# A change to a kernel

A Trainium2 kernel in raw Bass. Each change is traced through the code before it is run; then its result is given, and at the end why.

## The inputs

The reference program's inputs, by name, type and shape:

~~~text
L0_attn_a_x: float32 [1, 2048, 128]
L0_attn_a_W_K: float32 [16, 64, 128]
L0_attn_a_W_Q: float32 [16, 64, 128]
L0_attn_a_W_V: float32 [16, 64, 128]
L0_attn_a_W_O: float32 [128, 1024]
L0_attn_b_w_qkv: float32 [384, 128]
L0_attn_b_b_qkv: float32 [384]
L0_attn_b_w_out: float32 [128, 128]
L0_attn_b_b_out: float32 [128]
L0_ffn_w_red: float32 [128, 16]
L0_ffn_wg: float32 [8, 16]
L0_ffn_w1: float32 [8, 128, 512]
L0_ffn_b1: float32 [8, 512]
L0_ffn_w2: float32 [8, 512, 128]
L0_ffn_b2: float32 [8, 128]
~~~

## The kernel

This version passes the check below. Parts that the changes do not touch are left out, as marked.

~~~python
from contextlib import ExitStack
import concourse.bass as bass
from concourse import mybir
F32 = mybir.dt.float32
F32R = mybir.dt.float32r
BF16 = mybir.dt.bfloat16
I32 = mybir.dt.int32
U32 = mybir.dt.uint32
ALU = mybir.AluOpType
ACT = mybir.ActivationFunctionType
AX = mybir.AxisListType
P = 128
BANK = 512
MASKED = -1e30
LN_EPS = 1e-5
class Shapes:
    def __init__(self, x, w_k, w_g, w_1):
        self.T, self.D = x.shape[1], x.shape[2]
        self.H, self.DH = w_k.shape[0], w_k.shape[1]
        self.NT = self.T // P
        self.NC = self.T // BANK
        self.TPC = BANK // P
        self.PAIRS = self.H * self.DH // P
        self.HL = 16
        self.E, self.GD = w_g.shape
        self.FCH = w_1.shape[2] // P
        self.SLOTS = -(-(self.NT + self.E - 1) // 4) * 4
def make_identity(pool, tile, done, ready):
    pool.memset(tile, 0.0).then_inc(done, 1)
    pool.wait_ge(done, 1)
    pool.affine_select(out=tile, in_=tile, compare_op=ALU.not_equal, fill=1.0, base=0,
                       pattern=[[-1, P]], channel_multiplier=1).then_inc(ready, 1)
def attention(nc, shp, keep, x_in, w_k, w_q, w_v, w_o, fetch):
    T, D, DH, NT, NC, TPC, PAIRS = shp.T, shp.D, shp.DH, shp.NT, shp.NC, shp.TPC, shp.PAIRS
    x, ident = keep["x"], keep["ident"]
    SCALE = float(DH) ** -0.5
    RING = 5
    STEPS = NT // 2
    UNITS = 4 * STEPS
    SLOTS = 8
    def row(u):
        return u // 4 * 2 + u % 4 // 2
    def chunks(u):
        return row(u) // TPC + 1
    def width(u, c):
        return min(BANK, (row(u) + 1) * P - c * BANK)
    first_chunk = [sum(chunks(b) for b in range(u)) for u in range(UNITS + 1)]
    N_SC = first_chunk[UNITS]
    first_group = [j * (j + 1) // 2 for j in range(STEPS + 1)]
    N_GR = first_group[STEPS]
    N_PJ = 2 * NC
    N_V = NC
    def back_of(j):
        items = []
        for g in range(j + 1):
            items += [("turn", j, 0, g), ("turn", j, 1, g)]
            if g:
                items += [("value", j, g - 1, 0), ("value", j, g - 1, 1)]
        return items + [("value", j, j, 0), ("value", j, j, 1)]
    def spread(items, slots, skip):
        n = slots - skip
        return [[]] * skip + [items[len(items) * i // n:len(items) * (i + 1) // n] for i in range(n)]
    def exp_slot(c, ne):
        return max(c - 1, 0)
    def issue_order(projections):
        order, dealt = [], []
        for w in range(UNITS + 1):
# ... lines 68 to 73 left out
            for k in range(max(ns, ne)):
                if k < ns:
                    order.append(("score", w, k))
                if k == 0 and w % 4 == 1 and w > 4:
                    order.append(("sums", w // 4 - 1))
                    if w > 8:
                        order += [("out", w // 4 - 2), ("add", w // 4 - 2)]
                order += dealt.pop(0) if dealt else []
                order += [("exp", w - 1, c) for c in range(ne) if exp_slot(c, ne) == k]
        j = STEPS - 1
        order += [("sums", j), ("out", j - 1), ("add", j - 1)]
        if not projections:
            return order + back_of(j) + [("out", j), ("add", j)]
        for i, items in enumerate(spread(back_of(j), N_PJ, 0)):
# ... lines 88 to 92 left out
    with ExitStack() as ctx:
        def sb(name, shape, dt=F32):
            return ctx.enter_context(nc.sbuf_tensor("at_" + name, shape, dt))
        sems = []
        def sem(name):
            sems.append(nc.alloc_semaphore("at_" + name))
            return sems[-1]
        ps = [ctx.enter_context(nc.psum_tensor(f"at_ps{i}", [P, BANK], F32)) for i in range(8)]
# ... lines 101 to 139 left out
        N_SET = 4 * PAIRS // TPC + NC
        FIRST_MANY = next(u for u in range(UNITS) if chunks(u) > 1)
        N_CMAX = N_SC - first_chunk[FIRST_MANY]
        FIRST_SUMS = FIRST_MANY // 4
        N_RSUM = STEPS - FIRST_SUMS
        with nc.Block() as block:
            @block.sync
            def _(sp):
                sp.dma_start(x[:, :, :], x_in[0].rearrange("(t p) d -> p t d", p=P)).then_inc(s_xin, 16)
                for i, (n, w) in enumerate((("q", w_q), ("k", w_k), ("v", w_v))):
                    sp.dma_start(wnat[n], w.rearrange("h f d -> (h f) d").rearrange("(a p) d -> p a d", p=P)).then_inc(s_win[i], 16)
                sp.dma_start(wnat_o, w_o).then_inc(s_win[3], 16)
                fetch(sp)
            @block.gpsimd
            def _(pool):
                pool.sem_inc(s_probT[0], 1)
                pool.sem_inc(s_probT[1], 1)
                pool.sem_inc(s_acc2, 1)
                make_identity(pool, ident[:, :], s_c0, s_const)
                make_identity(pool, identb[:, :], s_c1, s_const)
                pool.memset(maskb[:, :], 0.0).then_inc(s_c2, 1)
                pool.wait_ge(s_c2, 1)
                pool.affine_select(out=maskb[:, :], in_=maskb[:, :], compare_op=ALU.is_ge, fill=MASKED, base=0,
                                   pattern=[[-1, P]], channel_multiplier=1).then_inc(s_const, 1)
                pool.memset(wo_bd[:, :, :, :], 0.0).then_inc(s_const, 1)
                pool.wait_ge(s_setcp, N_SET - NC)
                def projection_weights(pair):
                    for fix, n in ((wk_fix, "k"), (wq_fix, "q")):
                        last = pool.tensor_copy(fix[:, :], wT[n][:, bass.ds(pair, 1), :].rearrange("d a f -> d (a f)"))
                    last.then_inc(s_wfix, 1)
                projection_weights(0)
                with pool.Fori(0, PAIRS - 1) as pair:
                    pool.wait_ge(s_proj, N_PJ * (pair + 1))
                    projection_weights(pair + 1)
            @block.vector
            def _(dve):
# ... lines 176 to 187 left out
                def run(items, pair, made):
                    for it in items:
                        if it[0] == "score":
# ... lines 191 to 198 left out
                            if c == chunks(u) - 1:
                                dve.wait_ge(s_cmax, N_CMAX * pair + k + 1 - first_chunk[FIRST_MANY])
                                dve.tensor_reduce(nmax[:, u % SLOTS:u % SLOTS + 1], cmax[:, u % SLOTS, 0:c + 1], AX.X, ALU.max,
                                                  negate=True).then_inc(s_nmax, 1)
                        elif it[0] == "turn" and it[2] == 1:
                            _, j, h, g = it
                            n, w = first_group[j] + g, (4 if g < j else 3) * P
                            dve.wait_ge(s_turn[1], N_GR * pair + n + 1)
                            dve.tensor_copy(probT[1][n % 2][:, 0:w], turn_ps[1][:, 0:w]).then_inc(s_probT[1], 1)
                        elif it[0] == "sums":
                            j = it[1]
                            n, k = chunks(4 * j), j % 2
# ... lines 211 to 216 left out
                            dve.reciprocal(rinv[:, k, :], rsum[:, k, :]).then_inc(s_rinv, 1)
                        elif it[0] == "add":
                            j = it[1]
                            dve.wait_ge(s_rinv, STEPS * pair + j + 1)
                            dve.wait_ge(s_o, STEPS * pair + j + 1)
                            for h, done in enumerate((s_acc1, s_acc2)):
# ... lines 223 to 228 left out
                                last.then_inc(done, 1)
                        elif it[0] == "project":
                            kind, c = divmod(it[1], NC)
                            cols = slice(c * BANK, (c + 1) * BANK)
# ... lines 233 to 249 left out
            def _(act):
                act.wait_ge(s_aggr, NT)
                act.activation(rstd[:, :], mv[:, :, 1], ACT.Sqrt, bias=keep["eps"][:, 0:1]).then_inc(s_std, 1)
                W_GROUPS = PAIRS // TPC
# ... lines 254 to 256 left out
                for i in range(N_SET):
                    act.wait_ge(s_setT, i + 1)
                    if i < 3 * W_GROUPS:
                        last = act.activation(dst[i], ps[i % 8][:, :], ACT.Copy)
                    elif i < 4 * W_GROUPS:
                        pairs = slice(TPC * (i - 3 * W_GROUPS), TPC * (i - 3 * W_GROUPS + 1))
                        for h in range(2):
# ... lines 264 to 270 left out
                def run(items, pair, made):
                    for it in items:
                        if it[0] == "exp":
# ... lines 274 to 279 left out
                            act.activation(prob[j % 2][u % 4][:, c * BANK:c * BANK + w], ring[k % RING][:, 0:w], ACT.Exp,
                                           bias=nmax[:, u % SLOTS:u % SLOTS + 1],
                                           accum_out=esum[:, j % 2, u % 4, c:c + 1]).then_inc(s_exp, 1)
                        elif it[0] == "turn" and it[2] == 0:
                            _, j, h, g = it
                            n, w = first_group[j] + g, (4 if g < j else 3) * P
                            act.wait_ge(s_turn[0], N_GR * pair + n + 1)
                            act.activation(probT[0][n % 2][:, 0:w], turn_ps[0][:, 0:w], ACT.Copy).then_inc(s_probT[0], 1)
                        elif it[0] == "value" and it[2] == it[1] and it[3] == 1:
                            j = it[1]
                            act.wait_ge(s_z, STEPS * pair + j + 1)
                            act.activation(zT[j % 2][:, :], z_ps, ACT.Copy).then_inc(s_zT, 1)
                        elif it[0] == "project":
                            kind, c = divmod(it[1], NC)
                            cols = slice(c * BANK, (c + 1) * BANK)
# ... lines 295 to 303 left out
                            last.then_inc(s_hi, 1)
                        elif it[0] == "vproject":
                            m = it[1]
                            act.wait_ge(s_vproj, N_V * made + m + 1)
# ... lines 308 to 314 left out
            def _(pe):
# ... lines 316 to 330 left out
                def free_bank(use, pair, made):
                    before = use - RING
                    if before < 0:
                        uses, made = N_SC + N_PJ + N_V, made - 1
                        before = max(u for u in range(uses) if u % RING == use % RING)
                    if before >= N_SC + N_PJ:
                        pe.wait_ge(s_v, N_V * made + before - N_SC - N_PJ + 1)
                    elif before >= N_SC:
                        pe.wait_ge(s_lo, N_PJ * made + before - N_SC + 1)
                    else:
                        pe.wait_ge(s_exp, N_SC * pair + before + 1)
                def run(items, pair, made, first):
                    for it in items:
                        if it[0] == "score":
# ... lines 345 to 356 left out
                            last.then_inc(s_score, 1)
                        elif it[0] == "turn":
                            _, j, h, g = it
                            n = first_group[j] + g
# ... lines 361 to 367 left out
                            last.then_inc(s_turn[h], 1)
                        elif it[0] == "value":
                            _, j, g, b = it
                            n, t = first_group[j] + g, 2 * g + b
# ... lines 372 to 384 left out
                            if last_tile:
                                last.then_inc(s_z, 1)
                        elif it[0] == "out":
                            j = it[1]
                            pe.wait_ge(s_zT, STEPS * pair + j + 1)
# ... lines 390 to 393 left out
                            last.then_inc(s_o, 1)
                        elif it[0] == "project":
                            i = it[1]
                            kind, c = divmod(i, NC)
                            if i == 0:
                                pe.wait_ge(s_wfix, made + 1)
                            if not first or i >= RING:
                                free_bank(N_SC + i, pair, made)
                            pe.matmul(ring[(N_SC + i) % RING][:, :], (wk_fix, wq_fix)[kind][:, :], xnT[:, c * BANK:(c + 1) * BANK],
                                      start=True, stop=True).then_inc(s_proj, 1)
                        elif it[0] == "vproject":
                            m = it[1]
                            free_bank(N_SC + N_PJ + m, pair, made)
# ... lines 407 to 418 left out
def layernorm_steps(keep, shp, stats, mv, rstd, s_stat, s_aggr, s_std, s_rstd):
    x = keep["x"]
    def on_vector(dve):
        for t in range(shp.NT):
            dve.bn_stats(stats[:, t, :], x[:, t, :]).then_inc(s_stat, 1)
        for t in range(shp.NT):
            dve.wait_ge(s_stat, t + 1)
            dve.bn_aggr(mv[:, t, :], stats[:, t, :]).then_inc(s_aggr, 1)
        dve.wait_ge(s_std, 1)
        dve.reciprocal(rstd[:, :], rstd[:, :]).then_inc(s_rstd, 1)
        dve.wait_ge(s_rstd, 1)
    def on_scalar(act):
        act.wait_ge(s_aggr, shp.NT)
        act.activation(rstd[:, :], mv[:, :, 1], ACT.Sqrt, bias=keep["eps"][:, 0:1]).then_inc(s_std, 1)
    return on_vector, on_scalar
def skewed(eng, tiles, ring, offsets, emit):
    deepest = max(offsets.values())
    head = -(-(deepest + ring) // ring) * ring
    def peeled(steps):
        for n in steps:
            for stage, off in offsets.items():
                if 0 <= n - off < tiles:
                    emit(stage, 0, n - off)
    peeled(range(head))
    with eng.Fori(head // ring, tiles // ring) as turn:
        for phase in range(ring):
            for stage, off in offsets.items():
                emit(stage, turn, phase - off)
    peeled(range(tiles, tiles + deepest))
def static_tile(turn, c):
    return c if isinstance(turn, int) else None
def ffn(nc, shp, keep, tag, w_red, w_g, scratch_in, scratch_out):
    T, D, NT, NC, TPC = shp.T, shp.D, shp.NT, shp.NC, shp.TPC
    E, GD, FCH, SLOTS = shp.E, shp.GD, shp.FCH, shp.SLOTS
    x, ident, wall = keep["x"], keep["ident"], keep["wall"]
    W1, W2, B1, B2 = keep["wall_cols"]
    WCOLS = keep["wall"].shape[2]
    U = 4
    with ExitStack() as ctx:
        def sb(name, shape, dt=F32):
            return ctx.enter_context(nc.sbuf_tensor(tag + name, shape, dt))
        sems = []
        def sem(name):
            sems.append(nc.alloc_semaphore(tag + name))
            return sems[-1]
        ps = [ctx.enter_context(nc.psum_tensor(f"{tag}ps{i}", [P, BANK], F32)) for i in range(8)]
# ... lines 465 to 499 left out
        def by_tile(ap):
            return ap.rearrange("p e t -> p t e")
        with nc.Block() as block:
            @block.sync
            def _(sp):
                sp.dma_start(wred[:, :], w_red).then_inc(s_gin, 16)
                sp.dma_start(wg[:, :], w_g).then_inc(s_wg, 16)
                sp.wait_ge(s_scat, 16 * NT)
                def emit(stage, turn, c):
                    s, k, n = U * turn + c, c % U, turn + c // U
                    if stage == "load":
                        if static_tile(turn, c) is None or c >= U:
                            sp.wait_ge(s_xsTp, s - U + 1)
                        sp.dma_start(xs[k][:, :], scratch_in[bass.ds(s * P, P), :]).then_inc(s_xs[k], 16)
                    else:
                        sp.wait_ge(s_ys, s + 1)
                        sp.dma_start(scratch_out[bass.ds(s * P, P), :], ys[k][:, :]).then_inc(s_store[k], 16)
                skewed(sp, SLOTS, U, {"load": 0, "store": U}, emit)
                for k in range(U):
                    sp.wait_ge(s_store[k], 16 * (SLOTS // U))
            @block.gpsimd
            def _(pool):
                pool.wait_ge(keep["s_scratch"], 16)
                pool.wait_ge(s_pos, 1)
                for t in range(NT):
                    pool.indirect_dma_start(scratch_in[:, :], bass.IndirectOffsetOnAxis(ap=pos_u[:, t:t + 1], axis=0),
                                            xn[:, t, :], None).then_inc(s_scat, 16)
                for k in range(U):
                    pool.wait_ge(s_store[k], 16 * (SLOTS // U))
                for t in range(NT):
                    pool.indirect_dma_start(got[:, t, :], None, scratch_out[:, :],
                                            bass.IndirectOffsetOnAxis(ap=pos_u[:, t:t + 1], axis=0)).then_inc(s_got[t // TPC], 16)
            @block.vector
            def _(dve):
                links = [0]
                def link(ins):
                    links[0] += 1
                    ins.then_inc(s_chain, 1)
                    dve.wait_ge(s_chain, links[0])
# ... lines 539 to 571 left out
                link(dve.tensor_reduce(tiles[:, :], over[:, :, :], AX.X, ALU.add))
                link(dve.tensor_tensor_scan(ends[:, :], keep["ones8"][:, :], tiles[:, :], 0.0, ALU.mult, ALU.add))
                link(dve.tensor_tensor(starts[:, :], ends[:, :], tiles[:, :], ALU.subtract))
                link(dve.scalar_tensor_tensor(place[:, :, :], starts[:, :].unsqueeze(2).to_broadcast([P, E, NT]), float(P), excl[:, :, :],
                                              ALU.mult, ALU.add))
                link(dve.tensor_tensor(place[:, :, :], rank, place[:, :, :], ALU.add))
                link(dve.tensor_tensor(place[:, :, :], place[:, :, :], onehot[:, :, :], ALU.mult))
                link(dve.tensor_reduce(pos[:, :], by_tile(place[:, :, :]), AX.X, ALU.add))
                dve.tensor_copy(pos_u[:, :], pos[:, :]).then_inc(s_pos, 1)
                link(dve.tensor_tensor(passed[:, :, :], keep["slots"][:, :, :], ends[0:1, :].unsqueeze(1).to_broadcast([1, SLOTS, E]), ALU.is_ge))
                link(dve.tensor_reduce(slot_f[:, :], passed[:, :, :], AX.X, ALU.add))
                dve.tensor_scalar(slot_e[:, :], slot_f[:, :], float(E - 1), None, ALU.min).then_inc(s_slot, 1)
                dve.wait_ge(keep["s_wall"], 16 * (2 * FCH + 2))
                dve.wait_ge(s_slot, 1)
                def emit(stage, turn, c):
                    s, k = U * turn + c, c % U
                    if stage == "weights":
                        if static_tile(turn, c) is None or c >= U:
                            dve.wait_ge(s_ys, s - U + 1)
                        e = dve.value_load(slot_e[0:1, bass.ds(s, 1)], min_val=0, max_val=E - 1)
                        dve.tensor_copy(wfix[k][:, :], wall[:, bass.ds(e, 1), :].rearrange("p a n -> p (a n)")).then_inc(s_w, 1)
                    elif stage == "xT":
                        dve.wait_ge(s_xsTp, s + 1)
                        dve.tensor_copy(xsT[k][:, :], ps[c % 2][:, 0:P]).then_inc(s_xsT, 1)
                    else:
                        dve.wait_ge(s_y, s + 1)
                        if static_tile(turn, c) is None or c >= U:
                            dve.wait_ge(s_store[k], 16 * (turn + c // U))
                        dve.tensor_tensor(ys[k][:, :], ps[4 + c % 2][:, 0:D], wfix[k][:, B2], ALU.add).then_inc(s_ys, 1)
                skewed(dve, SLOTS, U, {"weights": 0, "xT": 0, "y": 2}, emit)
                for t in range(NT):
                    dve.wait_ge(s_got[t // TPC], 16 * TPC)
                    dve.scalar_tensor_tensor(x[:, t, :], got[:, t, :], score[:, t:t + 1], x[:, t, :], ALU.mult, ALU.add)
            @block.scalar
            def _(act):
                ln_scalar(act)
                act.wait_ge(s_wgsq, 1)
                act.activation(wgr[:, :], wgs[:, :], ACT.Sqrt).then_inc(s_std, 1)
                for c in range(NC):
                    act.wait_ge(s_xnTp, c + 1)
                    act.activation(xnT[:, c * BANK:(c + 1) * BANK], ps[c][:, :], ACT.Copy).then_inc(s_xnT, 1)
                act.wait_ge(s_sub, 1)
                act.activation(ex[:, :, :], sub[:, :, :], ACT.Exp).then_inc(s_ex, 1)
                def emit(stage, turn, c):
                    s, k = U * turn + c, c % U
                    act.wait_ge(s_w, s + 1)
                    act.wait_ge(s_h, s + 1)
                    for f in range(FCH):
                        last = act.activation(hT[k][:, f, :], ps[2 + c % 2][:, f * P:(f + 1) * P], ACT.Gelu,
                                              bias=wfix[k][:, B1.start + f:B1.start + f + 1])
                    last.then_inc(s_gelu, 1)
                skewed(act, SLOTS, U, {"gelu": 1}, emit)
            @block.tensor
            def _(pe):
                for t in range(NT):
                    pe.wait_ge(s_xn, t + 1)
                    last = pe.transpose(ps[t // TPC][:, t % TPC * P:(t % TPC + 1) * P], xn[:, t, :], ident[:, :])
                    if t % TPC == TPC - 1:
                        last.then_inc(s_xnTp, 1)
                pe.wait_ge(s_wgn, 1)
                pe.transpose(wgT_ps, wgn[:, :], ident[0:E, 0:E]).then_inc(s_wgTp, 1)
                pe.wait_ge(s_gin, 16)
                for c in range(NC):
                    pe.wait_ge(s_xnT, c + 1)
                    if c >= 2:
                        pe.wait_ge(s_redT, c - 1)
                    pe.matmul(ps[4 + c % 2][0:GD, :], wred[:, :], xnT[:, c * BANK:(c + 1) * BANK],
                              start=True, stop=True).then_inc(s_red, 1)
                pe.wait_ge(s_wgT, 1)
                for t in range(NT):
                    pe.wait_ge(s_redT, t // TPC + 1)
                    last = pe.matmul(lg[:, t, :], redT[:, t * P:(t + 1) * P], wgnT[:, :], start=True, stop=True)
                last.then_inc(s_lg, 1)
                pe.wait_ge(s_hot, 1)
                hot = onehot[:, :, :].rearrange("p e t -> p (e t)")
                pe.matmul(rank_ps[:, 0:E * NT], keep["before"][:, :], hot, start=True, stop=True)
                pe.matmul(rank_ps[:, E * NT:2 * E * NT], keep["all"][:, :], hot, start=True, stop=True).then_inc(s_rank, 1)
                def emit(stage, turn, c):
                    s, k = U * turn + c, c % U
                    first = static_tile(turn, c) is not None and c < 2
                    if stage == "xT":
                        pe.wait_ge(s_xs[k], 16 * (turn + c // U + 1))
                        if not first:
                            pe.wait_ge(s_xsT, s - 1)
                        pe.transpose(ps[c % 2][:, 0:P], xs[k][:, :], ident[:, :]).then_inc(s_xsTp, 1)
                    elif stage == "h":
                        pe.wait_ge(s_xsT, s + 1)
                        pe.wait_ge(s_w, s + 1)
                        if not first:
                            pe.wait_ge(s_gelu, s - 1)
                        for f in range(FCH):
                            last = pe.matmul(ps[2 + c % 2][:, f * P:(f + 1) * P], wfix[k][:, f * P:(f + 1) * P], xsT[k][:, :],
                                             start=True, stop=True)
                        last.then_inc(s_h, 1)
                    else:
                        pe.wait_ge(s_gelu, s + 1)
                        if not first:
                            pe.wait_ge(s_ys, s - 1)
                        for f in range(FCH):
                            last = pe.matmul(ps[4 + c % 2][:, 0:D], hT[k][:, f, :], wfix[k][:, W2.start + f * D:W2.start + (f + 1) * D],
                                             start=f == 0, stop=f == FCH - 1)
                        last.then_inc(s_y, 1)
                skewed(pe, SLOTS, U, {"xT": 0, "h": 1, "y": 2}, emit)
        nc.clear_and_free_semaphores(sems)
        nc.all_engine_barrier()
def linear_attention(nc, shp, keep, w_qkv, b_qkv, w_out, b_out):
    D, NT = shp.D, shp.NT
    HL, DL = shp.HL, D // shp.HL
    VX = HL * (DL + 1)
    OUTER = D * (DL + 1)
    EPS = 1e-6
    U = 2
    x, ident = keep["x"], keep["ident"]
    with ExitStack() as ctx:
        def sb(name, shape, dt=F32):
            return ctx.enter_context(nc.sbuf_tensor("li_" + name, shape, dt))
        def pair(name, shape):
            return [sb(f"{name}{k}", shape) for k in range(U)]
        sems = []
        def sem(name):
            sems.append(nc.alloc_semaphore("li_" + name))
            return sems[-1]
        sums_ps = ctx.enter_context(nc.psum_tensor("li_sums", [P, 3 * BANK], F32))
        xT_ps, z_ps, qT_ps, st_ps, y_ps = (ctx.enter_context(nc.psum_tensor("li_" + n, [P, BANK], F32))
                                           for n in ("xTp", "zp", "qTp", "stp", "yp"))
        delta, inter = st_ps[:, 0:VX], st_ps[:, VX:2 * VX]
        oT_ps, out_ps = y_ps[:, 0:P], y_ps[:, P:P + D]
        stats, mv, rstd = sb("stats", [P, NT, 6]), sb("mv", [P, NT, 2]), sb("rstd", [P, NT])
        w_nat, wo_nat = sb("w_nat", [P, 3, D]), sb("wo_nat", [P, D])
        wT = sb("wT", [P, 4, P])
        b_row, bo_all = sb("b_row", [1, 3 * D]), sb("bo_all", [P, D])
        ones = sb("ones", [1, P])
        upto = sb("upto", [P, P])
        block_mask = sb("block_mask", [P, HL, DL + 1])
        xn, xT = pair("xn", [P, D]), pair("xT", [D, P])
        neg, ex = pair("neg", [P, 2 * D]), pair("ex", [P, 2 * D])
        qk, v1 = pair("qk", [P, 2 * D]), pair("v1", [P, HL, DL + 1])
        outer, prod = pair("outer", [P, HL, DL, DL + 1]), sb("prod", [P, D, DL + 1])
        qT, fresh, state = pair("qT", [D, P]), pair("fresh", [P, VX]), pair("state", [P, VX])
        own, tot = sb("own", [P, HL, DL + 1]), sb("tot", [P, HL, DL + 1])
        den, o, oT = sb("den", [P, HL]), pair("o", [P, HL, DL]), pair("oT", [P, P])
        s_in, s_bias, s_bout = sem("s_in"), sem("s_bias"), sem("s_bout")
        s_c, s_const, s_init = sem("s_c"), sem("s_const"), sem("s_init")
        s_stat, s_aggr, s_std, s_rstd = sem("s_stat"), sem("s_aggr"), sem("s_std"), sem("s_rstd")
        s_wTp, s_wT = sem("s_wTp"), sem("s_wT")
        s_xn, s_xTp, s_xT, s_z, s_neg, s_ex, s_v, s_qk = (sem(n) for n in ("s_xn", "s_xTp", "s_xT", "s_z", "s_neg", "s_ex", "s_v", "s_qk"))
        s_outer, s_sums, s_prod, s_delta, s_fresh, s_state, s_inter = (
            sem(n) for n in ("s_outer", "s_sums", "s_prod", "s_delta", "s_fresh", "s_state", "s_inter"))
        s_qTp, s_qT, s_own, s_tot, s_den, s_rden, s_o, s_oTp, s_oT, s_out, s_xb, s_x = (
            sem(n) for n in ("s_qTp", "s_qT", "s_own", "s_tot", "s_den", "s_rden", "s_o", "s_oTp", "s_oT", "s_out", "s_xb", "s_x"))
        ln_vector, ln_scalar = layernorm_steps(keep, shp, stats, mv, rstd, s_stat, s_aggr, s_std, s_rstd)
        def first(turn, c):
            return static_tile(turn, c) == 0
        with nc.Block() as block:
            @block.sync
            def _(sp):
                sp.dma_start(w_nat[:, :, :], w_qkv.rearrange("(a p) d -> p a d", p=P)).then_inc(s_in, 16)
                sp.dma_start(wo_nat[:, :], w_out).then_inc(s_in, 16)
                sp.dma_start(b_row[:, :], b_qkv.unsqueeze(0)).then_inc(s_bias, 16)
                sp.dma_start(bo_all[:, :], b_out.unsqueeze(0).to_broadcast([P, D])).then_inc(s_bout, 16)
            @block.gpsimd
            def _(pool):
                pool.memset(upto[:, :], 1.0).then_inc(s_c, 1)
                pool.memset(block_mask[:, :, :], 1.0).then_inc(s_c, 1)
                pool.memset(ones[:, :], 1.0).then_inc(s_const, 1)
                for k in range(U):
                    pool.memset(v1[k][:, :, DL:DL + 1], 1.0).then_inc(s_const, 1)
                    pool.memset(state[k][:, :], 0.0).then_inc(s_const, 1)
                pool.wait_ge(s_c, 2)
                pool.affine_select(out=upto[:, :], in_=upto[:, :], compare_op=ALU.is_ge, fill=0.0, base=0,
                                   pattern=[[1, P]], channel_multiplier=-1).then_inc(s_const, 1)
                pool.affine_select(out=block_mask[:, :, :], in_=block_mask[:, :, :], compare_op=ALU.is_ge, fill=0.0, base=0,
                                   pattern=[[-DL, HL], [0, DL + 1]], channel_multiplier=1).then_inc(s_c, 1)
                pool.wait_ge(s_c, 3)
                pool.affine_select(out=block_mask[:, :, :], in_=block_mask[:, :, :], compare_op=ALU.is_ge, fill=0.0, base=DL - 1,
                                   pattern=[[DL, HL], [0, DL + 1]], channel_multiplier=-1).then_inc(s_const, 1)
                pool.wait_ge(s_const, 2 * U + 3)
                pool.wait_ge(s_bout, 16)
                def emit(stage, turn, c):
                    t, k = U * turn + c, c % U
                    if stage == "bias":
                        pool.wait_ge(s_xn, t + 1)
                        rows = x[:, bass.ds(t, 1), :].rearrange("p a d -> p (a d)")
                        pool.tensor_tensor(rows, rows, bo_all[:, :], ALU.add).then_inc(s_xb, 1)
                    elif stage == "state":
                        pool.wait_ge(s_fresh, t + 1)
                        if not first(turn, c):
                            pool.wait_ge(s_state, t)
                        pool.tensor_tensor(state[k][:, :], state[1 - k][:, :], fresh[k][:, :], ALU.add).then_inc(s_state, 1)
                    else:
                        pool.wait_ge(s_qk, t + 1)
                        pool.wait_ge(s_v, t + 1)
                        kk = qk[k][:, D:2 * D].rearrange("p (h d) -> p h d", d=DL).unsqueeze(3).to_broadcast([P, HL, DL, DL + 1])
                        vv = v1[k][:, :, :].unsqueeze(2).to_broadcast([P, HL, DL, DL + 1])
                        pool.tensor_tensor(outer[k][:, :, :, :], kk, vv, ALU.mult).then_inc(s_outer, 1)
                skewed(pool, NT, U, {"bias": 0, "outer": 1, "state": 2}, emit)
            @block.vector
            def _(dve):
                ln_vector(dve)
                dve.wait_ge(s_const, 2 * U + 3)
                def emit(stage, turn, c):
                    t, k = U * turn + c, c % U
                    if stage == "norm":
                        rows = x[:, bass.ds(t, 1), :].rearrange("p a d -> p (a d)")
                        mean = mv[:, bass.ds(t, 1), 0:1].rearrange("p a b -> p (a b)")
                        dve.tensor_scalar(xn[k][:, :], rows, mean, rstd[:, bass.ds(t, 1)], ALU.subtract, ALU.mult).then_inc(s_xn, 1)
                    elif stage == "y":
                        dve.wait_ge(s_out, t + 1)
                        dve.wait_ge(s_xb, t + 1)
                        rows = x[:, bass.ds(t, 1), :].rearrange("p a d -> p (a d)")
                        dve.tensor_tensor(rows, out_ps, rows, ALU.add).then_inc(s_x, 1)
                    elif stage == "sums":
                        dve.wait_ge(s_delta, t + 1)
                        dve.tensor_tensor(fresh[k][:, :], delta, block_mask[:, :, :].rearrange("p h e -> p (h e)"), ALU.mult).then_inc(s_fresh, 1)
                        dve.wait_ge(s_sums, t + 1)
                        dve.tensor_tensor(prod[:, :, :], sums_ps[:, 0:OUTER].rearrange("p (c e) -> p c e", e=DL + 1),
                                          qk[k][:, 0:D].unsqueeze(2).to_broadcast([P, D, DL + 1]), ALU.mult).then_inc(s_prod, 1)
                    elif stage == "features":
                        dve.wait_ge(s_ex, t + 1)
                        dve.scalar_tensor_tensor(qk[k][:, :], z_ps[:, 0:2 * D], 0.0, ex[k][:, :], ALU.max, ALU.add).then_inc(s_qk, 1)
                    else:
                        dve.wait_ge(s_prod, t + 1)
                        dve.tensor_reduce(own[:, :, :], prod[:, :, :].rearrange("p (h d) e -> p h e d", d=DL), AX.X, ALU.add).then_inc(s_own, 1)
                        dve.wait_ge(s_inter, t + 1)
                        dve.wait_ge(s_own, t + 1)
                        dve.tensor_tensor(tot[:, :, :], inter.rearrange("p (h e) -> p h e", e=DL + 1), own[:, :, :], ALU.add).then_inc(s_tot, 1)
                        dve.wait_ge(s_tot, t + 1)
                        dve.tensor_scalar(den[:, :].unsqueeze(2), tot[:, :, DL:DL + 1], EPS, None, ALU.add).then_inc(s_den, 1)
                        dve.wait_ge(s_den, t + 1)
                        dve.reciprocal(den[:, :], den[:, :]).then_inc(s_rden, 1)
                        dve.wait_ge(s_rden, t + 1)
                        dve.tensor_tensor(o[k][:, :, :], tot[:, :, 0:DL], den[:, :].unsqueeze(2).to_broadcast([P, HL, DL]), ALU.mult).then_inc(s_o, 1)
                skewed(dve, NT, U, {"norm": 0, "y": 5, "heads": 3, "features": 1, "sums": 2}, emit)
            @block.scalar
            def _(act):
                act.wait_ge(s_const, 2 * U + 3)
                ln_scalar(act)
                act.wait_ge(s_wTp, 1)
                act.activation(wT[:, :, :].rearrange("p a f -> p (a f)"), sums_ps[:, 0:BANK], ACT.Copy).then_inc(s_wT, 1)
                def emit(stage, turn, c):
                    t, k = U * turn + c, c % U
                    if stage == "qT":
                        act.wait_ge(s_qTp, t + 1)
                        act.activation(qT[k][:, :], qT_ps[:, 0:P], ACT.Copy).then_inc(s_qT, 1)
                    elif stage == "xT":
                        act.wait_ge(s_xTp, t + 1)
                        act.activation(xT[k][:, :], xT_ps[:, 0:P], ACT.Copy).then_inc(s_xT, 1)
                    elif stage == "z":
                        act.wait_ge(s_z, t + 1)
                        act.activation(neg[k][:, :], z_ps[:, 0:2 * D], ACT.Relu, scale=-1.0).then_inc(s_neg, 1)
                        act.activation(v1[k][:, :, 0:DL], z_ps[:, 2 * D:3 * D].rearrange("p (h e) -> p h e", e=DL), ACT.Copy).then_inc(s_v, 1)
                        act.wait_ge(s_neg, t + 1)
                        act.activation(ex[k][:, :], neg[k][:, :], ACT.Exp, scale=-1.0).then_inc(s_ex, 1)
                    else:
                        act.wait_ge(s_oTp, t + 1)
                        act.activation(oT[k][:, :], oT_ps, ACT.Copy).then_inc(s_oT, 1)
                skewed(act, NT, U, {"z": 1, "xT": 0, "qT": 2, "oT": 4}, emit)
            @block.tensor
            def _(pe):
                pe.wait_ge(s_in, 32)
                for a in range(3):
                    pe.transpose(sums_ps[:, a * P:(a + 1) * P], w_nat[:, a, :], ident[:, :])
                pe.transpose(sums_ps[:, 3 * P:4 * P], wo_nat[:, :], ident[:, :]).then_inc(s_wTp, 1)
                pe.wait_ge(s_const, 2 * U + 3)
                pe.wait_ge(s_bias, 16)
                pe.wait_ge(s_wT, 1)
                def emit(stage, turn, c):
                    t, k = U * turn + c, c % U
                    if stage == "y":
                        pe.wait_ge(s_oT, t + 1)
                        pe.matmul(out_ps, oT[k][:, :], wT[:, 3, :], start=True, stop=True).then_inc(s_out, 1)
                    elif stage == "sums":
                        pe.wait_ge(s_qk, t + 1)
                        if not first(turn, c):
                            pe.wait_ge(s_qT, t)
                        pe.transpose(qT_ps[:, 0:P], qk[k][:, 0:D], ident[:, :]).then_inc(s_qTp, 1)
                        pe.wait_ge(s_v, t + 1)
                        if not first(turn, c):
                            pe.wait_ge(s_tot, t)
                        pe.matmul(delta, qk[k][:, D:2 * D], v1[k][:, :, :].rearrange("p h e -> p (h e)"),
                                  start=True, stop=True).then_inc(s_delta, 1)
                        pe.wait_ge(s_outer, t + 1)
                        if not first(turn, c):
                            pe.wait_ge(s_prod, t)
                        flat = outer[k][:, :, :, :].rearrange("p h d e -> p (h d e)")
                        for a in range(0, OUTER, BANK):
                            b = min(a + BANK, OUTER)
                            last = pe.matmul(sums_ps[:, a:b], upto[:, :], flat[:, a:b], start=True, stop=True)
                        last.then_inc(s_sums, 1)
                        pe.wait_ge(s_qT, t + 1)
                        pe.wait_ge(s_fresh, t + 1)
                        if not first(turn, c):
                            pe.wait_ge(s_state, t)
                        pe.matmul(inter, qT[k][:, :], state[1 - k][:, :], start=True, stop=True).then_inc(s_inter, 1)
                    elif stage == "xT":
                        pe.wait_ge(s_xn, t + 1)
                        if not first(turn, c):
                            pe.wait_ge(s_xT, t)
                        pe.transpose(xT_ps[:, 0:P], xn[k][:, :], ident[:, :]).then_inc(s_xTp, 1)
                    elif stage == "z":
                        pe.wait_ge(s_xT, t + 1)
                        if not first(turn, c):
                            pe.wait_ge(s_qk, t)
                            pe.wait_ge(s_v, t)
                        pe.matmul(z_ps[:, 0:3 * D], xT[k][:, :], wT[:, 0:3, :].rearrange("p a f -> p (a f)"), start=True, stop=False)
                        pe.matmul(z_ps[:, 0:3 * D], ones[:, :], b_row[:, :], start=False, stop=True).then_inc(s_z, 1)
                    else:
                        pe.wait_ge(s_o, t + 1)
                        if not first(turn, c):
                            pe.wait_ge(s_x, t)
                        pe.transpose(oT_ps, o[k][:, :, :].rearrange("p h e -> p (h e)"), ident[:, :]).then_inc(s_oTp, 1)
                skewed(pe, NT, U, {"y": 5, "z": 1, "xT": 0, "sums": 2, "oT": 4}, emit)
        nc.clear_and_free_semaphores(sems)
        nc.all_engine_barrier()
def prepare(nc, shp, keep, f_w1, f_b1, f_w2, f_b2, scratch_in):
    E, FCH, D, NT, SLOTS = shp.E, shp.FCH, shp.D, shp.NT, shp.SLOTS
    W1, W2, B1, B2 = keep["wall_cols"]
    wall = keep["wall"]
    s_z, s_c = keep["s_z"], keep["s_c"]
    with nc.Block() as block:
        @block.vector
        def _(dve):
            dve.memset(keep["eps"][:, :], LN_EPS)
            dve.memset(keep["zeros"][:, :], 0.0).then_inc(s_z, 1)
            dve.memset(keep["ones8"][:, :], 1.0)
            dve.memset(keep["all"][:, :], 1.0)
            dve.wait_ge(s_c, 1)
            dve.tensor_scalar(keep["restart"][:, :, :], keep["restart"][:, :, :], 1.0, None, ALU.min)
        @block.gpsimd
        def _(pool):
            pool.iota(keep["restart"][:, :, :], pattern=[[0, E], [1, NT]], base=0, channel_multiplier=0,
                      allow_small_or_imprecise_dtypes=True).then_inc(s_c, 1)
            pool.iota(keep["full"][:, :, :], pattern=[[0, E], [P, NT]], base=0, channel_multiplier=0,
                      allow_small_or_imprecise_dtypes=True)
            pool.iota(keep["prio"][:, :, :], pattern=[[0, NT], [-1, E]], base=E, channel_multiplier=0,
                      allow_small_or_imprecise_dtypes=True)
            pool.iota(keep["slots"][:, :, :], pattern=[[1, SLOTS], [0, E]], base=0, channel_multiplier=0,
                      allow_small_or_imprecise_dtypes=True)
            pool.memset(keep["before"][:, :], 1.0).then_inc(s_c, 1)
            pool.wait_ge(s_c, 2)
            pool.affine_select(out=keep["before"][:, :], in_=keep["before"][:, :], compare_op=ALU.is_gt, fill=0.0, base=0,
                               pattern=[[1, P]], channel_multiplier=-1)
    def fetch(sp):
        sp.wait_ge(s_z, 1)
        sp.dma_start(scratch_in.rearrange("(s p) d -> p s d", p=P),
                     keep["zeros"][:, :].unsqueeze(1).to_broadcast([P, SLOTS, D])).then_inc(keep["s_scratch"], 16)
        sp.dma_start(wall[:, :, W1], f_w1.rearrange("e d f -> d e f")).then_inc(keep["s_wall"], 16)
        for f in range(FCH):
            sp.dma_start(wall[:, :, W2.start + f * D:W2.start + (f + 1) * D],
                         f_w2[:, f * P:(f + 1) * P, :].rearrange("e p d -> p e d")).then_inc(keep["s_wall"], 16)
            sp.dma_start(wall[:, :, B1.start + f:B1.start + f + 1],
                         f_b1[:, f * P:(f + 1) * P].rearrange("e (p a) -> p e a", a=1), allow_slow_non_contiguous=True).then_inc(keep["s_wall"], 16)
        sp.dma_start(wall[:, :, B2], f_b2.unsqueeze(0).to_broadcast([P, E, D])).then_inc(keep["s_wall"], 16)
    return fetch
def bass_hybrid_layers(nc, a_x, w_k, w_q, w_v, w_o, b_wqkv, b_bqkv, b_wout, b_bout,
                       f_wred, f_wg, f_w1, f_b1, f_w2, f_b2, out):
    shp = Shapes(a_x, w_k, f_wg, f_w1)
    NT, D, E = shp.NT, shp.D, shp.E
    hid = shp.FCH * P
    scratch_in = nc.dram_tensor("slots_in", (shp.SLOTS * P, D), F32).ap()
    scratch_out = nc.dram_tensor("slots_out", (shp.SLOTS * P, D), F32).ap()
    with ExitStack() as ctx:
        def sb(name, shape, dt=F32):
            return ctx.enter_context(nc.sbuf_tensor(name, shape, dt))
        keep = {
            "x": sb("x", [P, NT, D]), "ident": sb("ident", [P, P]), "eps": sb("eps", [P, 1]), "zeros": sb("zeros", [P, D]),
            "wall": sb("wall", [P, E, 2 * hid + shp.FCH + D]),
            "wall_cols": (slice(0, hid), slice(hid, 2 * hid), slice(2 * hid, 2 * hid + shp.FCH),
                          slice(2 * hid + shp.FCH, 2 * hid + shp.FCH + D)),
            "restart": sb("restart", [P, E, NT]), "full": sb("full", [P, E, NT]), "prio": sb("prio", [P, NT, E]),
            "slots": sb("slots", [1, shp.SLOTS, E]), "ones8": sb("ones8", [P, E]),
            "before": sb("before", [P, P], BF16), "all": sb("all", [P, P], BF16),
        }
        for n in ("s_z", "s_c", "s_scratch", "s_wall"):
            keep[n] = ctx.enter_context(nc.semaphore(n))
        s_out = ctx.enter_context(nc.semaphore("s_out"))
        fetch = prepare(nc, shp, keep, f_w1, f_b1, f_w2, f_b2, scratch_in)
        attention(nc, shp, keep, a_x, w_k, w_q, w_v, w_o, fetch)
        ffn(nc, shp, keep, "f0_", f_wred, f_wg, scratch_in, scratch_out)
        linear_attention(nc, shp, keep, b_wqkv, b_bqkv, b_wout, b_bout)
        ffn(nc, shp, keep, "f1_", f_wred, f_wg, scratch_in, scratch_out)
        with nc.Block() as block:
            @block.sync
            def _(sp):
                sp.dma_start(out[0].rearrange("(t p) d -> p t d", p=P), keep["x"][:, :, :]).then_inc(s_out, 16)
                sp.wait_ge(s_out, 16)
_INS = ['L0_attn_a_x', 'L0_attn_a_W_K', 'L0_attn_a_W_Q', 'L0_attn_a_W_V', 'L0_attn_a_W_O',
        'L0_attn_b_w_qkv', 'L0_attn_b_b_qkv', 'L0_attn_b_w_out', 'L0_attn_b_b_out',
        'L0_ffn_w_red', 'L0_ffn_wg', 'L0_ffn_w1', 'L0_ffn_b1', 'L0_ffn_w2', 'L0_ffn_b2']
_OUTS = [((1, 2048, 128), 'float32')]
def kernel(**inputs):
    import numpy as _np
    import concourse.bacc as _bacc
    from concourse import mybir as _mybir
    from concourse.bass_utils import run_bass_kernel_spmd as _run
    nc = _bacc.Bacc("TRN2", target_bir_lowering=False, num_devices=1)
    arrays, args = {}, []
    for name in _INS:
        a = _np.ascontiguousarray(inputs[name])
        arrays[f"in_{name}_dram"] = a
        args.append(nc.dram_tensor(f"in_{name}_dram", a.shape, _mybir.dt.from_np(a.dtype), kind="ExternalInput").ap())
    for i, (shape, dtype) in enumerate(_OUTS):
        dt = _mybir.dt.from_np(_np.dtype(dtype))
        args.append(nc.dram_tensor(f"out_{i}_dram", shape, dt, kind="ExternalOutput").ap())
    bass_hybrid_layers(nc, *args)
    r = _run(nc, [arrays], core_ids=[0])
    got = tuple(r.results[0][f"out_{i}_dram"] for i in range(len(_OUTS)))
    return got[0]
~~~

## The check

Each version is built for the chip and then run in the instruction-level simulator with its race detector on. The run must end, and the outputs must be finite and agree with the reference within bounds. A version can fail by a data race, a semaphore race, a deadlock, NaN or inf, wrong values, a read of memory that it has not written, or a refusal by the build. The simulator fills memory that was never written with NaN and refuses most reads of bytes that still belong to an earlier tile.

## Change 1, to the kernel above

~~~diff
--- before.py
+++ after.py
@@ -694,7 +694,7 @@
         sums_ps = ctx.enter_context(nc.psum_tensor("li_sums", [P, 3 * BANK], F32))
         xT_ps, z_ps, qT_ps, st_ps, y_ps = (ctx.enter_context(nc.psum_tensor("li_" + n, [P, BANK], F32))
                                            for n in ("xTp", "zp", "qTp", "stp", "yp"))
-        delta, inter = st_ps[:, 0:VX], st_ps[:, VX:2 * VX]
+        delta, inter = qT_ps[:, P:P + VX], st_ps[:, 0:VX]
         oT_ps, out_ps = y_ps[:, 0:P], y_ps[:, P:P + D]
         stats, mv, rstd = sb("stats", [P, NT, 6]), sb("mv", [P, NT, 2]), sb("rstd", [P, NT])
         w_nat, wo_nat = sb("w_nat", [P, 3, D]), sb("wo_nat", [P, D])
@@ -825,7 +825,7 @@
                     else:
                         act.wait_ge(s_oTp, t + 1)
                         act.activation(oT[k][:, :], oT_ps, ACT.Copy).then_inc(s_oT, 1)
-                skewed(act, NT, U, {"z": 1, "xT": 0, "qT": 2, "oT": 4}, emit)
+                skewed(act, NT, U, {"qT": 2, "z": 1, "xT": 0, "oT": 4}, emit)
             @block.tensor
             def _(pe):
                 pe.wait_ge(s_in, 32)
@@ -840,14 +840,14 @@
                     if stage == "y":
                         pe.wait_ge(s_oT, t + 1)
                         pe.matmul(out_ps, oT[k][:, :], wT[:, 3, :], start=True, stop=True).then_inc(s_out, 1)
-                    elif stage == "sums":
+                    elif stage == "qT":
                         pe.wait_ge(s_qk, t + 1)
                         if not first(turn, c):
-                            pe.wait_ge(s_qT, t)
+                            pe.wait_ge(s_fresh, t)
                         pe.transpose(qT_ps[:, 0:P], qk[k][:, 0:D], ident[:, :]).then_inc(s_qTp, 1)
+                    elif stage == "sums":
                         pe.wait_ge(s_v, t + 1)
-                        if not first(turn, c):
-                            pe.wait_ge(s_tot, t)
+                        pe.wait_ge(s_qT, t + 1)
                         pe.matmul(delta, qk[k][:, D:2 * D], v1[k][:, :, :].rearrange("p h e -> p (h e)"),
                                   start=True, stop=True).then_inc(s_delta, 1)
                         pe.wait_ge(s_outer, t + 1)
@@ -858,9 +858,8 @@
                             b = min(a + BANK, OUTER)
                             last = pe.matmul(sums_ps[:, a:b], upto[:, :], flat[:, a:b], start=True, stop=True)
                         last.then_inc(s_sums, 1)
-                        pe.wait_ge(s_qT, t + 1)
-                        pe.wait_ge(s_fresh, t + 1)
                         if not first(turn, c):
+                            pe.wait_ge(s_tot, t)
                             pe.wait_ge(s_state, t)
                         pe.matmul(inter, qT[k][:, :], state[1 - k][:, :], start=True, stop=True).then_inc(s_inter, 1)
                     elif stage == "xT":
@@ -880,7 +879,7 @@
                         if not first(turn, c):
                             pe.wait_ge(s_x, t)
                         pe.transpose(oT_ps, o[k][:, :, :].rearrange("p h e -> p (h e)"), ident[:, :]).then_inc(s_oTp, 1)
-                skewed(pe, NT, U, {"y": 5, "z": 1, "xT": 0, "sums": 2, "oT": 4}, emit)
+                skewed(pe, NT, U, {"y": 5, "qT": 2, "z": 1, "xT": 0, "sums": 2, "oT": 4}, emit)
         nc.clear_and_free_semaphores(sems)
         nc.all_engine_barrier()
 def prepare(nc, shp, keep, f_w1, f_b1, f_w2, f_b2, scratch_in):
~~~

### Trace

1. Hunks in order.
 - `delta` moves from `st_ps[:, 0:VX]` to `qT_ps[:, P:P + VX]`; `inter` moves to `st_ps[:, 0:VX]`.
 - ACT offsets: `qT` is emitted first in each step.
 - PE: a new stage `qT` holds the transpose and waits `s_fresh >= t` instead of `s_qT >= t`. `sums` keeps `s_v`, gains `s_qT >= t + 1` before `delta`, and loses `s_tot` there.
 - Before `inter`, the waits on `s_qT` and `s_fresh` go; `s_tot >= t` arrives beside `s_state >= t`.
 - PE offsets gain `"qT": 2` between `y` and `z`.

2. Shapes. D = 128, HL = 16, DL = 8, VX = 144. `qT_ps` uses columns 0:128 and 128:272 of 512 fp32. `inter` uses 0:144. Each stays in one bank, and no tensor is added.

3. Can two engines meet in the `qT_ps` bank? Tile t runs: PE transpose, ACT copy after `s_qTp >= t+1`, PE `delta` after `s_qT >= t+1`, DVE `fresh` after `s_delta >= t+1`. The transpose of t+1 waits `s_fresh >= t+1`. Tile 0 has no predecessor; at t = 7 the wait is 7, met by fresh(0..6). The accesses form a closed chain across all three engines.

4. Do the accumulate bits matter? Each write there is a complete transpose or a single matmul with `start=True`. Clearing bits does not clear data, and nothing accumulates onto either region later.

5. `st_ps` now holds only `inter`. inter(t) waits `s_tot >= t`, so inter(t-1) has been read; DVE reads inter(t) after `s_inter >= t+1`.

6. inter(t) reads `state[1 - k]`, written by Pool state(t-1), whose count is t: `s_state >= t` covers it. For t = 0 it reads state[1], memset before `s_const` reaches 2*U+3 = 7. `qT[k]` is covered by `s_qT >= t+1` earlier in the same stage.

7. Does removing `s_tot` before `delta` let Pool overwrite state too early? state(t+1) writes the buffer inter(t) reads, after `s_fresh >= t+2`. DVE step t+3 emits heads(t), which waits `s_inter >= t+1`, before sums(t+1), which makes fresh(t+1). inter(0) is therefore complete before state(1) writes state[1]; likewise at every later tile.

8. `fresh[k]` reuse: fresh(t) needs delta(t), issued after inter(t-1), whose `s_state >= t-1` covers Pool state(t-2). No overwrite precedes that read.

9. `qT[k]` reuse: ACT qT(t) follows the transpose of t, which waits fresh(t-1). DVE ran heads(t-2) in step t+1 before that fresh, with `s_inter >= t-1`. So inter(t-2) has finished reading.

10. `qk[k]` and `v1[k]`: z(t) on PE is in step t+1, after qT(t-2) and sums(t-2) in step t; the skill's TensorE page says matmuls complete in program order. sums(t-2) had also waited `s_outer >= t-1`. features(t) comes behind `s_ex`, after z(t), and after DVE's heads(t-2) in the same step, whose wait `s_prod >= t-1` covers DVE's own read in sums(t-2). delta(t)'s `s_qk` wait stands in stage `qT` of the same step.

11. Does the order deadlock? Step n on PE: y(n-5), qT(n-2), z(n-1), xT(n), sums(n-2), oT(n-4). qT(n-2) needs features(n-2) and fresh(n-3), both from DVE step n-1, which need only PE through step n-1. ACT step n starts with qT(n-2), then z(n-1), xT(n), matching PE. sums(n-2) needs ACT qT of step n and Pool outer of step n-1. inter(n-2) needs heads(n-3), in DVE step n after norm(n) and y(n-5); those need PE y(n-5), first in the step, and heads needs inter(n-3) of step n-1. oT(n-4) needs heads(n-4) from step n-1 and DVE y(n-5). Every edge points backwards.

12. Ends. First steps: n = 2 emits qT(0), z(1), xT(2), sums(0); inter(0) has no extra waits. PE head is 8, so turns 4 to 7 cover steps 8 to 15, then 16 to 20; the last qT(15) and sums(15) fall in step 17 with `s_fresh >= 15`. ACT's head is 6, yet its stage order per step is the same. Negative `c` gives the right parity through `c % U`.

13. Semaphores: each has the same single incrementer as before, and waits are monotone. `s_fresh` merely gains a waiter on PE, and `clear_and_free_semaphores` follows the block.

14. The left-out lines belong to other phases. The riskiest access is `delta` beside the transposed queries in one bank; `pe.wait_ge(s_qT, t + 1)` and `pe.wait_ge(s_fresh, t)` close it. State reuse is closed by heads preceding sums on DVE. The forecast is a pass.

Verdict before the run: it passes the check (chance of passing: 93 in 100).

### Result

The version passed the check.

## Why change 1 passed

A near version failed with a data race:

~~~text
PsumBankConflict: PSUM bank conflict (core 0): DVE READ(li_qTp) and the earlier PE WRITE(li_qTp) both use PSUM bank 5, partitions 0-31, and nothing orders them: the earlier instruction is PE instruction #5508 and engine DVE is only synchronized with PE instructions through #5504.
Prior Instruction I-6066 :  PE Matmult wait:S[li_s_qT]>=1 out=[dt.float32@li_qTp_set:[[512, 128], [1, 128]]] in=[dt.float32@ident_set:[[128, 128], [1, 128]], dt.float32@li_qk1_set:[[256, 128], [1, 128]]] start_tensor_calc=True stop_tensor_calc=True is_transpose=True tile_size=(128, 128) tile_position=(0, 0)  update:S[li_s_qTp]++1
[cut]
~~~

From that version to this one (the hunks that bear on the fault; 3 others are left out):

~~~diff
--- before.py
+++ after.py
@@ -695,5 +695,5 @@
         xT_ps, z_ps, qT_ps, st_ps, y_ps = (ctx.enter_context(nc.psum_tensor("li_" + n, [P, BANK], F32))
                                            for n in ("xTp", "zp", "qTp", "stp", "yp"))
-        delta, inter = st_ps[:, 0:VX], qT_ps[:, P:P + VX]
+        delta, inter = qT_ps[:, P:P + VX], st_ps[:, 0:VX]
         oT_ps, out_ps = y_ps[:, 0:P], y_ps[:, P:P + D]
         stats, mv, rstd = sb("stats", [P, NT, 6]), sb("mv", [P, NT, 2]), sb("rstd", [P, NT])
@@ -841,12 +841,12 @@
                         pe.wait_ge(s_oT, t + 1)
                         pe.matmul(out_ps, oT[k][:, :], wT[:, 3, :], start=True, stop=True).then_inc(s_out, 1)
-                    elif stage == "sums":
+                    elif stage == "qT":
                         pe.wait_ge(s_qk, t + 1)
                         if not first(turn, c):
-                            pe.wait_ge(s_qT, t)
+                            pe.wait_ge(s_fresh, t)
                         pe.transpose(qT_ps[:, 0:P], qk[k][:, 0:D], ident[:, :]).then_inc(s_qTp, 1)
+                    elif stage == "sums":
                         pe.wait_ge(s_v, t + 1)
-                        if not first(turn, c):
-                            pe.wait_ge(s_fresh, t)
+                        pe.wait_ge(s_qT, t + 1)
                         pe.matmul(delta, qk[k][:, D:2 * D], v1[k][:, :, :].rearrange("p h e -> p (h e)"),
                                   start=True, stop=True).then_inc(s_delta, 1)
~~~

The easiest place to break is bank `li_qTp`, where two products now share a PSUM bank. PE writes the transpose, ACT copies it out, PE writes `delta`, and DVE reads `delta` to make `fresh`. In order, `s_qTp`, `pe.wait_ge(s_qT, t + 1)`, `s_delta` and `pe.wait_ge(s_fresh, t)` order each pair. The last wait holds the next transpose until DVE has finished reading the bank. `inter` sits alone in `st_ps`, and `pe.wait_ge(s_tot, t)` guards its reuse.

In the near version `inter` was `qT_ps[:, P:P + VX]`, and the transpose's wait for the bank was `s_qT >= t`, which shows that ACT's copy is done and says nothing of DVE's read of `inter`. The message names that transpose, "wait:S[li_s_qT]>=1", so it is tile 1's, against "DVE READ(li_qTp)". The only DVE read there was `tot` reading `inter`, likely tile 0's. The lines shown put no `s_tot` wait before that transpose; a later one, before `inter`, would come too late for it.

The deciding rule is that two engines on one bank and quadrant must be ordered even at disjoint columns. The message applies it and the skill's PSUM page states it.

The dropped `s_fresh` wait before `inter` was needed while `delta` and `inter` shared `st_ps`; they no longer do.

On a chip. No chip run of this version is shown, and a pass in the simulator leaves that open.

The trace in hindsight. The forecast was right. Step 3 decided it, with steps 5 and 7 closing `inter` and the state buffers. One side remark is false: step 13 says "`s_fresh` merely gains a waiter on PE". The passing kernel's PE already had `pe.wait_ge(s_fresh, t + 1)` before `inter`; that wait is removed and `pe.wait_ge(s_fresh, t)` stands before the transpose, so PE has one such wait before and after. The recounted numbers hold: VX = 144, columns 128:272, PE head 8, ACT head 6, turns 4 to 7, last wait 15. The result agrees with step 11's finding of no deadlock. No step rests on left-out lines, since `linear_attention` is printed whole.

To carry over. When a PSUM region moves into another region's bank, list every engine's access to that bank in one tile's cycle, and check that the first write of the next tile waits for the last reader of either region, not only for the reader of its own columns.
